# A change to a kernel

A Trainium2 kernel in Tile. Each change is traced through the code before it is run; then its result is given, and at the end why.

## The inputs

From the reference program:

~~~python
kernel_name = 'mk_macaron_d2_jaxref_r8_47e290'
~~~

The reference program's inputs, by name, type and shape:

~~~text
L0_attn_x: float32 [2, 1024, 128]
L0_attn_W_qkv: float32 [384, 128]
L0_attn_b_qkv: float32 [384]
L0_ffn_Win: float32 [128, 64]
L0_ffn_bin_: float32 [64]
L0_ffn_W1: float32 [64, 16]
L0_ffn_b1: float32 [64, 16]
L0_ffn_W2: float32 [64, 16]
L0_ffn_b2: float32 [64]
L0_ffn_Wout: float32 [64, 128]
L0_ffn_bout: float32 [128]
L1_attn_Wi_f: float32 [772, 128]
L1_attn_conv_w_f: float32 [512, 1, 4]
L1_attn_conv_b_f: float32 [512]
L1_attn_dt_bias_f: float32 [4]
L1_attn_A_log_f: float32 [4]
L1_attn_D_f: float32 [4]
L1_attn_norm_w_f: float32 [256]
L1_attn_Wo_f: float32 [128, 256]
L1_attn_Wi_b: float32 [772, 128]
L1_attn_conv_w_b: float32 [512, 1, 4]
L1_attn_conv_b_b: float32 [512]
L1_attn_dt_bias_b: float32 [4]
L1_attn_A_log_b: float32 [4]
L1_attn_D_b: float32 [4]
L1_attn_norm_w_b: float32 [256]
L1_attn_Wo_b: float32 [128, 256]
L1_ffn_gate_w: float32 [8, 128]
L1_ffn_w1: float32 [8, 128, 448]
L1_ffn_w2: float32 [8, 448, 128]
L1_ffn_w3: float32 [8, 128, 448]
~~~

## The kernel

This version passes the check below. Parts that the changes do not touch are left out, as marked.

~~~python
import math
from contextlib import ExitStack
from functools import partial
from itertools import chain
import numpy as np
import concourse.bass as bass
import concourse.tile as tile
from concourse import mybir
F32 = mybir.dt.float32
F32R = mybir.dt.float32r
I32 = mybir.dt.int32
AF = mybir.ActivationFunctionType
ALU = mybir.AluOpType
AX = mybir.AxisListType
PSUM = bass.MemoryType.PSUM
DRAM = bass.MemoryType.DRAM
B, T, D = 2, 1024, 128
NB = T // 128
E, CAP = 8, 320
NSLOT = E * CAP
FBS = (128, 128, 128, 64)
YB = 107
HOT = (6, 7)
WARM = 0
LOP = "PP"
KSE = "VAPP"
CHAIN = 3
NACT = 6
JORD = (4, 0, 5, 1, 6, 2, 7, 3)
EPS = 1e-5
SCALE = 1.0 / math.sqrt(8.0)
BOUND = 40.0
LG = "11"
RD = "11"
YF = "00"
YA = "00"
HP = "00"
AHEAD, CVP, LB, LC, SIDE0, SIDE = 1, 1, 1, 2, 4, 1
BUFS = dict(**{"as": 2}, raw=2, yg=3, rd=3, L=2, cth=1, xdt=2, xde=2, zs=2, ym=3, H=2, yT=2, xb=2, Gm=2, avs=1, o=2, mxq=1, sh=1, shh=1, shl=1)
SLOTS = (dict(xT="0", xn="1", cc="237"), dict(xT="4", xn="5", cc="689", r="68", sg="9", P="012374"))
E0 = dict(M="012345")
G1 = dict(A="6", B="7")
E1 = dict(M=("234567", "234567", "23567"))
L0 = dict(C="0", Q="1", T="1", R="2", Z="2", Y="3")
L1 = dict(C="4", Q="5", T="5", R="6", Z="6", Y="7")
H0 = dict(A="1")
H1 = dict(A="5")
P1 = dict(A="7")
F0 = dict(M="0123456")
F1 = dict(M=("01234567", "01234567", "01234567", "012345"), O="67")
def _bc(ap, shape):
    return ap.broadcast_to(shape)
class Net:
    def __init__(self, ctx, tc, I, out, stages=6):
        self.tc, self.nc, self.I, self.out, self.stages = tc, tc.nc, I, out, stages
        ec = ctx.enter_context
        pool = lambda st, name, **k: st.enter_context(tc.tile_pool(name=name, bufs=1, reuse_waits="tile", **k))
        self.cst = ec(tc.tile_pool(name="cst", bufs=1))
        self.sm = ec(tc.tile_pool(name="sm", bufs=2))
        self.dr = ec(tc.tile_pool(name="dr", bufs=1, space=DRAM))
        self.wp = pool(ctx, "wp")
        k4 = pool(ctx, "k4")
        A = ExitStack()
        self.big = pool(A, "att")
        with ExitStack() as S:
            self.ps, self.k4 = pool(S, "psA", space=PSUM), pool(S, "k4A")
            self.phase((dict(t="0123456789abc"),) * 2, False, A="012", B="34567")
            self.setup()
            self.run(self.ffn0(0, weights=self.ffnw))
            if stages > 1:
                self.attw()
                self.run(self.qkv(0))
            else:
                self.run(self.ffn0(1))
        self.k4 = k4
        if stages > 1:
            self.md = self.big2 = pool(A, "att2")
            with ExitStack() as S:
                self.ps = pool(S, "psB", space=PSUM)
                self.phase((dict(t="0123456"),) * 2, True, A="0", B="0")
                self.prep(0, 0)
                self.guard(0)
                self.attn(0, chain(self.clear(), self.ffn0(1), self.qkv(1)))
                self.prep(1, 0)
                self.guard(1)
                self.attn(1, self.early())
        A.close()
        P = ExitStack()
        self.ps = pool(P, "psC", space=PSUM)
        self.phase(SLOTS, False)
        self.big, self.mw, self.md = pool(ctx, "rest"), pool(ctx, "mw"), pool(ctx, "mdB")
        if stages > 3:
            self.moew()
        self.lnact = True
        pre = self.moe_pre if stages > 3 else None
        if stages > 2:
            self.go(1, G1, self.ffn0(1, pre))
        if stages > 3:
            self.go(0, E0, self.moe(0))
        if stages > 4:
            self.mambaw()
            self.go(1, E1, self.moe(1))
            self.banks[2:] = L0, L1
            self.go(0, H0, self.prelude(0))
            self.banks[1] = H1
            post = (lambda b, hot: [self.moe_pre(b, h, hot, True) for h in range(2)]) if stages > 5 else lambda b, hot: []
            self.mamba(0, [self.prelude(1)])
            self.banks[0] = H0
            self.mamba(1, post(0, ()))
            if stages > 5:
                self.go(1, P1, chain(*post(1, HOT)))
        elif stages > 3:
            self.go(0, {}, self.gather(0))
            self.go(1, E1, chain(self.moe(1), self.gather(1)))
        for b, f in enumerate((F0, F1)):
            if stages > 5:
                self.go(b, f, self.moe(b, HOT if b else ()))
                if b == 0:
                    self.go(b, f, self.gather(b))
            self.go(b, f, self.store(b))
        P.close()
    def go(self, b, banks, gen):
        self.banks[b] = banks
        for _ in gen:
            pass
    def store(self, b):
        for i in range(NB):
            self.nc.sync.dma_start(self.out[b, i * 128 : (i + 1) * 128, :], self.x[b][:, i, :])
            yield 0.2
    def early(self):
        if self.stages > 2:
            yield from self.ffn0(0, self.moe_pre if self.stages > 3 else None)
    def phase(self, slots, shadow, **banks):
        self.slots, self.shadow, self.banks, self.turn = slots, shadow, [banks, banks, {}, {}], {}
        self.wide = slots is SLOTS
        self.lnact = False
    @staticmethod
    def run(gen):
        for _ in gen:
            pass
    def pt(self, b, role, shape, name):
        q = self.banks[b].get(role) or self.banks[b]["M"]
        if not isinstance(q, str):
            q = q[min(self.step // 2, len(q) - 1)]
        k = self.turn[q] = self.turn.get(q, -1) + 1
        return self.ps.tile(shape, F32, name=name, tag="p" + q[k % len(q)], bufs=1)
    def t4(self, b, shape, name, role="t", dt=F32):
        q = self.slots[b].get(role) or self.slots[b]["t"]
        k = self.turn["s" + q] = self.turn.get("s" + q, -1) + 1
        c = q[k % len(q)]
        return (self.md if c in "789" and self.wide else self.k4).tile(shape, dt, name=name, tag="s" + c, bufs=1)
    def t1(self, b, shape, name, tag, dt=F32):
        return self.md.tile(shape, dt, name=name, tag=f"{tag}{b}", bufs=BUFS[tag])
    def ts(self, shape, name, b=0, dt=F32):
        n = math.prod(shape[1:])
        tag, bufs = ("ts1", 8) if n == 1 else ("ts16", 10) if n <= 16 else ("ts", 12)
        return self.sm.tile(shape, dt, name=name, tag=f"{tag}{b}", bufs=bufs)
    def ctile(self, name, shape, dt=F32):
        return self.cst.tile(shape, dt, name=name, tag=name)
    def cload(self, name, q=None, pool=None):
        ap = self.I[name]
        t = (pool or self.cst).tile(list(ap.shape), F32, name="c_" + name, tag="c_" + name)
        (q or self.nc.sync).dma_start(t, ap)
        return t
    def setup(self):
        nc, I = self.nc, self.I
        self.x, self.rt, self.lnout, self.lnh, self.ms, self.xc, self.cnt, self.sc, self.hot = [], {}, {}, {}, {}, {}, {}, {}, {}
        for b in range(B):
            self.x.append(self.ctile(f"x{b}", [128, NB, D]))
        self.loadx(0)
        self.fpk = self.wp.tile([128, 4, D], F32, name="fpk", tag="W2")
# ... lines 172 to 195 left out
        self.Xd = [self.dr.tile([NSLOT, D], F32, name=f"Xd{b}", tag=f"Xd{b}") for b in range(B)]
        self.vwd = self.dr.tile([len(HOT) * 2 * NB, 128], F32, name="vwd", tag="vwd")
        self.Yd = [self.dr.tile([NSLOT, D], F32, name=f"Yd{b}", tag=f"Yd{b}") for b in range(B)]
        self.gate = self.cload("gate", nc.scalar)
    def loadx(self, b):
        for h in range(2):
            rows = self.I["x"][b, h * 512 : (h + 1) * 512].rearrange("(i p) d -> p i d", p=128)
            self.nc.sync.dma_start(self.x[b][:, h * 4 : h * 4 + 4, :], rows)
    def warm(self):
        nc = self.nc
        z = self.t4(0, [128, 512], "z", dt=mybir.dt.bfloat16)
        nc.vector.memset(z, 0.0)
        for _ in range(WARM):
            nc.tensor.matmul(self.pt(0, "B", [128, 512], "pw"), z[:, 0:128], z, start=True, stop=True)
    def ffnw(self):
# ... lines 211 to 215 left out
        self.V = self.wp.tile([128, 8, D], F32, name="V", tag="W4")
# ... lines 217 to 231 left out
    def clear(self):
        nc = self.nc
        zz = self.t4(0, [128, 1024], "zz")
        nc.gpsimd.memset(zz, 0.0)
        for b in range(B):
            v = self.Xd[b].rearrange("(p r) d -> p (r d)", p=128)
            for s in range(0, 2560, 512):
                nc.sync.dma_start(v[:, s : s + 512], zz[:, 0:512])
            yield 1.0
    def mambaw(self):
        nc, I = self.nc, self.I
        self.wz = self.wp.tile([128, 512], F32, name="wz", tag="W2")
        nc.sync.dma_start(self.wz, I["wz"])
        nc.gpsimd.tensor_scalar(self.wz, self.wz, 0.5, 0.0, ALU.mult, ALU.add)
        self.wx = self.wp.tile([128, 2, 4, 128], F32, name="wx", tag="W4")
# ... lines 247 to 257 left out
        hb = self.mw.tile([128, 2, 8], F32, name="hb", tag="hb")
        nc.sync.dma_start(hb, I["headp"].partition_broadcast(128))
        self.dtb = hb[:, 0, :]
        self.Abc = self.mw.tile([128, 8], F32, name="Abc", tag="Abc")
# ... lines 262 to 264 left out
        self.Dg = self.mw.tile([128, 4, 128], F32, name="Dg", tag="Dg")
        for j in range(4):
            nc.gpsimd.tensor_scalar(self.Dg[:, j, :], self.ident, dc[:, j : j + 1], 0.0, ALU.mult, ALU.add)
        kr = self.mw.tile([128, 256], F32R, name="kr", tag="kr")
        kc = self.t1(1, [128, 256], "kc", "xdt")
        nc.sync.dma_start(kc, I["kmask"])
        nc.vector.tensor_copy(kr, kc)
        self.Kr = (kr[:, 0:128], kr[:, 128:256])
    def ln(self, b, h, half=False):
        nc = self.nc
        x = self.x[b]
        if self.lnh.get(b) is None:
            small = lambda name, w, n: self.sm.tile([128, NB] + w, F32, name=name, tag=f"{name}{b}", bufs=n)
            self.lnh[b] = small("st", [6], 2), small("mv", [2], 2), small("ve", [], 2), small("rs", [], 2), small("nm", [], 2)
            xT = None if half else self.t4(b, [128, T], "xT", "xT")
            self.lnout[b] = self.t4(b, [128, NB, D], "xn", "xn"), xT
            st, mv, ve, rs, nm = self.lnh[b]
        else:
            st, mv, ve, rs, nm = self.lnh[b]
            self.lnh[b] = None
        xn, xT = self.lnout[b]
        q = slice(h * 4, h * 4 + 4)
        for i in range(h * 4, h * 4 + 4):
            nc.vector.bn_stats(st[:, i, :], x[:, i, :])
            nc.vector.bn_aggr(mv[:, i, :], st[:, i, :])
        nc.vector.tensor_scalar(ve[:, q], mv[:, q, 1], EPS, None, ALU.add)
        nc.gpsimd.tensor_tensor(rs[:, q], ve[:, q], self.nhalf[:, q], ALU.pow)
        nc.vector.scalar_tensor_tensor(nm[:, q], mv[:, q, 0], -1.0, rs[:, q], ALU.mult, ALU.mult)
        for i in range(h * 4, h * 4 + 4):
            if not self.shadow and (i % 2 or self.lnact):
                nc.scalar.activation(xn[:, i, :], x[:, i, :], AF.Identity, bias=nm[:, i : i + 1], scale=rs[:, i : i + 1])
            else:
                nc.vector.tensor_scalar(xn[:, i, :], x[:, i, :], rs[:, i : i + 1], nm[:, i : i + 1], ALU.mult, ALU.add)
        yield 2.0
        pt = self.pt(b, "A", [128, 512], "pt")
        for i in range(4):
            nc.tensor.transpose(pt[:, i * 128 : (i + 1) * 128], xn[:, h * 4 + i, :], self.ident)
        if half:
            xT = self.lnout[b, h] = self.t1(b, [128, 512], "xTh", "L") if self.wide else self.t4(b, [128, 512], "xTh")
        else:
            xT = self.lnout[b, h] = xT[:, h * 512 : (h + 1) * 512]
        (nc.scalar.copy if h == 0 and not self.shadow else nc.vector.tensor_copy)(xT, pt)
        yield 1.0
    def proj(self, b, w, xT, n):
        ps = self.pt(b, "B", [128, 512], "proj")
        self.nc.tensor.matmul(ps, w, xT[:, n * 512 : (n + 1) * 512], start=True, stop=True)
        return ps
    def ffn0(self, b, then=None, weights=None):
        nc = self.nc
        for n in range(2):
            yield from self.ln(b, n)
        if weights:
            weights()
        fb = self.fbias[1 if self.shadow else 0]
        for n in range(2):
            xs = self.x[b][:, n * 4 : n * 4 + 4, :]
            nc.gpsimd.tensor_tensor(xs, xs, _bc(fb.unsqueeze(1), [128, 4, D]), ALU.add)
        xn, xT = self.lnout[b]
        x = self.x[b].rearrange("p i d -> p (i d)")
        for n in range(2):
            ps = self.proj(b, self.win2, xT, n)
            sg = self.t4(b, [128, 2, 512], "sg", "sg")
            s2 = sg[:, 0]
# ... lines 328 to 341 left out
            else:
# ... lines 343 to 345 left out
                def outs(r, w, last=False):
                    for i in range(4):
                        q = slice(i * 128, (i + 1) * 128)
                        nc.tensor.matmul(po[:, i, :], r[:, q], w, start=first[0], stop=last and i == 3)
                        first[0] = False
                for k, j in enumerate(JORD):
# ... lines 352 to 359 left out
                    if j < 8 - CHAIN:
                        outs(rj, self.V[:, j, :])
                    elif g is None:
                        g = sg[:, 1]
                        nc.vector.tensor_scalar(g, rj, self.w2c[:, j : j + 1], None, ALU.mult)
# ... lines 365 to 370 left out
            if then:
                yield from then(b, n)
    def attw(self):
        nc = self.nc
        self.wqkv = self.cload("wqkv", nc.scalar, self.big)
        self.bqk = self.cload("bqk", nc.scalar, self.big)
        self.bv = self.big.tile([128, D], F32, name="bv", tag="bv")
        nc.scalar.dma_start(self.bv, self.I["bv"].partition_broadcast(128))
        self.cs = self.cload("rope", nc.sync, self.big)
        qk = self.big.tile([128, 3, T], F32R, name="qk", tag="qk")
# ... lines 381 to 384 left out
        self.vaug = [self.big.tile([128, NB, 168], F32, name=f"va{b}", tag=f"va{b}") for b in range(B)]
# ... lines 386 to 388 left out
        self.shift = [self.dr.tile([32, T], F32, name=f"shift{b}", tag=f"shift{b}") for b in range(B)]
# ... lines 390 to 393 left out
    def flag(self):
# ... lines 395 to 409 left out
        fl = self.sm.tile([1, 1], I32, name="fl", tag="fl", bufs=1)
        nc.vector.tensor_scalar(fl, bm, (BOUND / (SCALE * (D + 1))) ** 2, None, ALU.is_gt)
        self.rv = nc.values_load(fl[0:1, 0:1], min_val=0, max_val=1)
    def qkv(self, b):
        nc = self.nc
        for n in range(2):
            yield from self.ln(b, n)
        xn, xT = self.lnout[b]
        hl = [[self.big.tile([128, T], F32R, name="hl", tag="hl", bufs=8) for _ in range(2)] for _ in range(2)]
        for n in range(2):
            sl = slice(n * 512, (n + 1) * 512)
            for t in (1, 0):
                hi, lo = hl[t]
                r = self.t4(b, [128, 2, 512], "r01")
                for c in range(2):
                    pp = self.proj(b, self.wqkv[:, 2 * t + c, :], xT, n)
                    nc.vector.scalar_tensor_tensor(
                        r[:, c], pp, self.bqk[:, 2 * t + c : 2 * t + c + 1], self.cs[:, c, sl], ALU.add, ALU.mult
# ... lines 428 to 438 left out
        for n in range(2):
            pv = self.pt(b, "B", [128, 4, D], "pv")
            for i in range(4):
                q = n * 4 + i
                nc.tensor.matmul(pv[:, i, :], xT[:, q * 128 : (q + 1) * 128], self.wqkv[:, 4, :], start=True, stop=True)
                nc.vector.tensor_add(
                    va[:, q, 0:144].rearrange("p (h c) -> p h c", c=9)[:, :, 0:8],
# ... lines 446 to 449 left out
    def guard(self, b):
        nc, tc = self.nc, self.tc
        with tc.If(self.rv > 0):
            if True:
                q, k = (self.t4(b, [128, T], "rot") for _ in range(2))
                for r, (hi, lo) in zip((q, k), self.split[b]):
                    nc.vector.tensor_add(r, hi, lo)
                mxq = self.t1(b, [128, 16, NB], "mxq", "mxq")
                qm = self.t4(b, [128, T], "qm")
                for h in range(16):
                    nc.vector.tensor_scalar(qm, q, self.headm[:, h : h + 1], None, ALU.mult)
                    for i in range(NB):
                        mh = self.ts([128, 2], "mh")
                        for n in range(2):
# ... lines 464 to 474 left out
                for h in range(16):
                    for t, s in enumerate((shh, shl)):
                        nc.sync.dma_start(
                            self.shift[b][2 * h + t, :].rearrange("(i q) -> i q", q=128),
                            s.bitcast(F32)[h * NB : (h + 1) * NB, :],
                        )
    def prep(self, b, hg):
# ... lines 482 to 489 left out
        kS = self.big2.tile([128, 4, T], F32R, name="kS", tag="kS", bufs=2)
# ... lines 491 to 498 left out
    def shifts(self, b, hg):
        self.nc.sync.dma_start(self.ready[0].bitcast(F32)[96:104, :], self.shift[b][hg * 8 : hg * 8 + 8, :])
        return self.ready
    def attn(self, b, side):
        nc, tc = self.nc, self.tc
        va = self.vaug[b]
        S = {0: self.shifts(b, 0)}
        U = [(hg, n, kb) for hg in range(4) for n in range(2) for kb in range(NB)]
        P, av = {}, {}
        def scores(u):
            hg, n, kb = U[u]
            qS, kS = S[hg]
            P[u] = self.big2.tile([128, 4, 512], F32, name="P", tag="P", bufs=2)
            for pr in range(2):
                sc = self.ps.tile([128, 2, 512], F32, name="sc", tag="p2", bufs=3)
# ... lines 514 to 522 left out
        def values(u):
            hg, n, kb = U[u]
            if kb == 0:
                av[hg, n] = self.ps.tile([128, 512], F32, name="av", tag="av", bufs=1)
            p = P.pop(u)
            for h in range(4):
                c0 = (hg * 4 + h) * 9
                nc.tensor.matmul(
# ... lines 531 to 533 left out
                    start=(kb == 0),
                    stop=(kb == NB - 1),
                    tile_position=(0, h * 32),
                )
# ... lines 538 to 541 left out
        def finish(u):
            hg, n, kb = U[u]
            avs = av.pop((hg, n))
            pT = self.ps.tile([128, 2, 512], F32, name="pT", tag="p2", bufs=3)
# ... lines 546 to 548 left out
            rin = self.sm.tile([128, 4, 4, 1], F32, name="rin", tag="rin", bufs=2)
# ... lines 550 to 555 left out
        with tc.manual_schedule(engines={mybir.EngineType.PE, mybir.EngineType.Activation}):
            for u in range(len(U) + 2):
                if u < len(U):
                    hg, n, kb = U[u]
                    if n == 0 and kb == 2 and hg < 3:
                        self.prep(b, hg + 1)
                        S[hg + 1] = self.shifts(b, hg + 1)
                    scores(u)
                if 0 <= u - 1 < len(U):
                    values(u - 1)
                if u >= 2 and U[u - 2][2] == NB - 1:
                    finish(u - 2)
        with tc.high_priority(offset=tc.cur_priority - p0):
            self.run(side)
    def moew(self):
        nc = self.nc
        self.w13h, self.w13l = [], []
        self.w2 = self.big.tile([128, E, 4, D], F32, name="w2", tag="w2")
# ... lines 574 to 576 left out
        for e in range(E):
            t = self.big.tile([128, 2, 896], F32R, name="w13", tag=f"w13{e}")
            h, l = t[:, 0], t[:, 1]
            for k, c0 in enumerate(range(0, 896, 256)):
                c1 = min(c0 + 256, 896)
                raw = self.t1(1, [128, c1 - c0], "raw", ("xdt", "xde", "zs")[(4 * e + k) % 3])
                nc.sync.dma_start(raw, self.I["w13"][:, e, c0:c1])
                hk, lk = h[:, c0:c1], l[:, c0:c1]
# ... lines 585 to 589 left out
                else:
# ... lines 591 to 593 left out
                    nc.vector.tensor_sub(lk, raw, hk.bitcast(F32))
            self.w13h.append(h), self.w13l.append(l)
    def route(self, b, h, hot):
        lim = float(hot[0] * CAP if hot else NSLOT)
        nc = self.nc
        xT = self.lnout[b, h]
        sh3 = [128, 4, E]
        pl = self.pt(b, "A", sh3, "pl")
        for i in range(4):
            nc.tensor.matmul(pl[:, i, :], xT[:, i * 128 : (i + 1) * 128], self.gate, start=True, stop=True)
        st = lambda name, shape=sh3, dt=F32: self.ts(shape, name, b, dt)
        mx = st("lmx", [128, 4, 1])
        nc.vector.tensor_reduce(mx, pl, AX.X, ALU.max)
# ... lines 607 to 616 left out
        desc = self.desc.rearrange("p (i e) -> p i e", e=E)
        ohs, ms = [], []
        cur = p
        for k in range(2):
# ... lines 621 to 628 left out
            nc.vector.tensor_tensor(oh, eq, _bc(mm, sh3), ALU.is_equal)
            ohs.append(oh), ms.append(m)
            if k == 0:
                cur = st("p2")
                nc.vector.scalar_tensor_tensor(cur, oh, -2.0, p, ALU.mult, ALU.add)
        small = lambda name, w, dt=F32, n=1: self.sm.tile([128] + w, dt, name=name, tag=f"{name}{b}", bufs=n)
        if h == 0:
            self.rt[b] = small("ix", [2, NB], I32), small("ixg", [2, NB], I32), small("wk", [2, NB])
            self.hot[b] = small("dk", [2, NB]), small("mk", [2, NB])
            self.cnt[b] = small("cnt", [E, 4])
        ix, ixg, wk = self.rt[b]
        M = st("M", [128, E, 4])
# ... lines 641 to 668 left out
        nc.vector.tensor_copy(ixg[:, :, q], dg)
        if hot:
            dk, mk = self.hot[b]
            nc.gpsimd.tensor_copy(dk[:, :, q], d)
            for k in range(2):
                nc.gpsimd.tensor_scalar(mk[:, k, q], ms[k].rearrange("p i o -> p (i o)"), 0.5, 0.0, ALU.mult, ALU.add)
            dw = st("dw", [128, 2, 4])
        else:
# ... lines 677 to 679 left out
        for k in range(2):
            nc.vector.tensor_mul(wk[:, k, q], d[:, k], ms[k].rearrange("p i o -> p (i o)"))
        yield 1.0
    def onehot(self, b, hot):
        nc = self.nc
        dk, mk = self.hot[b]
        vw = self.ts([128, len(hot), 2, NB], "vw", b)
        for n, e in enumerate(hot):
            a = self.ts([128, 2, NB], "hota", b)
            nc.vector.tensor_scalar(a, dk, float(e * CAP), None, ALU.is_ge)
            nc.vector.scalar_tensor_tensor(a, dk, float((e + 1) * CAP), a, ALU.is_lt, ALU.mult)
            for c, m in enumerate((dk, mk)):
                t = self.ts([128, 2, NB], "hott", b)
                nc.vector.tensor_mul(t, a, m)
                nc.vector.tensor_add(vw[:, n, c, :], t[:, 0], t[:, 1])
        w = len(hot) * 2 * NB
        pv = self.pt(b, "M", [w, 128], "pvw")
        nc.tensor.transpose(pv, vw.rearrange("p n c i -> p (n c i)"), self.ident)
        row = self.t1(b, [w, 128], "vwT", "yT")
        nc.vector.tensor_copy(row, pv)
        nc.sync.dma_start(self.vwd, row)
        rows = self.vwd.rearrange("(n c h i) t -> n c h (i t)", n=len(hot), c=2, h=2)
        P = self.P = {e: [self.t4(b, [YB, T], "P", "P") for _ in range(3)] for e in hot}
        loads = [(n, h) for n in range(len(hot)) for h in range(2)]
        vu = {}
        def load(n, h):
            vu[n, h] = [self.t1(0, [YB, 512], "vb", tag) for tag in ("rd", "L")]
            for c, t in enumerate(vu[n, h]):
                nc.sync.dma_start(t, rows[n, c, h].partition_broadcast(YB))
        load(*loads[0])
        yield
        for k, (n, h) in enumerate(loads):
            v, u = vu[n, h]
            if k + 1 < len(loads):
                load(*loads[k + 1])
            for j in range(3):
                o = P[hot[n]][j][:, h * 512 : (h + 1) * 512]
                ins = nc.vector.tensor_scalar(o, v, self.slot[:YB, n, j : j + 1], None, ALU.is_equal)
                self.tc.keep_in_program_order(ins)
                nc.gpsimd.tensor_mul(o, o, u)
                yield
    def moe_pre(self, b, h, hot=(), full=False):
        nc, tc = self.nc, self.tc
        yield from self.ln(b, h, not full)
        yield from self.route(b, h, hot)
        xn = self.lnout[b][0]
        ix = self.rt[b][0]
        if h == 0:
            self.sc[b] = []
        for i in range(h * 4, h * 4 + 4):
            for k in range(2):
                ins = nc.gpsimd.indirect_dma_start(
                    out=self.Xd[b],
                    out_offset=bass.IndirectOffsetOnAxis(ap=ix[:, k, i : i + 1], axis=0),
                    in_=xn[:, i, :],
                    in_offset=None,
                    bounds_check=NSLOT - 1,
                    oob_is_err=False,
                )
                for q in self.sc[b]:
                    tc.declare_no_dep(ins.ins, q.ins, reason="the rows of a scatter are disjoint")
                self.sc[b].append(ins)
            yield 2.2
    def moe(self, b, hot=()):
        nc = self.nc
        xs, gs = {}, {}
        def mm(ps, e, c0, n=128):
            w = slice(c0, c0 + n)
            wh, wl, (xh, xl) = self.w13h[e], self.w13l[e], xs[e]
            nc.tensor.matmul(ps, wh[:, w], xh, start=True, stop=False)
            nc.tensor.matmul(ps, wh[:, w], xl, start=False, stop=False)
            nc.tensor.matmul(ps, wl[:, w], xh, start=False, stop=True)
        def gated(th, u, p1, p3):
            nc.scalar.activation(th, p1, AF.Tanh)
            nc.vector.scalar_tensor_tensor(u, th, 1.0, p3, ALU.add, ALU.mult)
            nc.vector.tensor_mul(u, u, p1)
        def block(e, f):
            p1, p3 = self.pt(b, "M", [128, CAP], "ph1"), self.pt(b, "M", [128, CAP], "ph3")
            mm(p1, e, (0, 128, 512)[f])
            mm(p3, e, (256, 384, 640)[f])
            u = self.t1(b, [128, CAP], "u", ("xdt", "xde", "zs")[f])
            gated(self.t1(b, [128, CAP], "th", "ym"), u, p1, p3)
            gs.setdefault(e, []).append(u)
        def tail(e):
            p = self.pt(b, "M", [128, CAP], "pht")
            mm(p, e, 768)
            th = self.t1(b, [128, CAP], "th", "ym")
            if e % 2 == 0:
                gs["t"] = self.t1(b, [128, CAP], "u", "H")
            u = gs["t"]
            gs[e].append(u)
            r, q = slice(64 * (e % 2), 64 * (e % 2) + 64), slice(64 - 64 * (e % 2), 128 - 64 * (e % 2))
            gated(th[r], u[r], p[r], p[q])
        self.step = 0
        self.xload(b, 0, xs)
        side = self.onehot(b, hot) if hot else iter(())
        for e in range(E):
            self.step = e
            block(e, 0)
            if e != 1:
                next(side, None)
            yield 1.4
            if e > 0:
                self.yout(b, e - 1, gs, hot)
            if hot and e == hot[0]:
                yield from self.gather(b)
            if e < E - 1:
                self.xload(b, e + 1, xs)
            yield 2.0
            for f in (1, 2):
                block(e, f)
                if e > 0:
                    next(side, None)
                yield 1.4
            tail(e)
            yield 0.7
        self.yout(b, E - 1, gs, hot)
        if hot:
            for h in range(2):
                xs = self.x[b][:, h * 4 : h * 4 + 4, :]
                nc.vector.tensor_add(xs, xs, self.acc[h])
        yield 4.0
    def gather(self, b, blocks=range(NB)):
        nc = self.nc
        Yd = self.Yd[b]
        ix, ixg, wk = self.rt[b]
        for i in blocks:
            for k in range(2):
                yg = self.t1(b, [128, D], "yg", "yg")
                nc.gpsimd.indirect_dma_start(
                    out=yg,
                    out_offset=None,
                    in_=Yd,
                    in_offset=bass.IndirectOffsetOnAxis(ap=ixg[:, k, i : i + 1], axis=0),
                    bounds_check=NSLOT - 1,
                    oob_is_err=False,
                )
                xi = self.x[b][:, i, :]
                nc.vector.scalar_tensor_tensor(xi, yg, wk[:, k, i : i + 1], xi, ALU.mult, ALU.add)
            yield 2.2
    def xload(self, b, e, xs):
# ... lines 821 to 834 left out
        xs[e] = xh, xl
    def yout(self, b, e, gs, hot=()):
        nc = self.nc
        Yd = self.Yd[b]
        py = self.pt(b, "X", [YB, 3, D], "py")
# ... lines 840 to 854 left out
        nc.scalar.copy(y, py)
        if e in hot:
            if e == hot[0]:
                self.acc = [self.pt(b, "O", [128, 4, D], "acc") for _ in range(2)]
            for h in range(2):
                for i in range(4):
                    for j in range(3):
                        q = h * 512 + i * 128
                        nc.tensor.matmul(
                            self.acc[h][:, i, :],
                            self.P[e][j][:, q : q + 128],
                            y[:, j, :],
                            start=(e == hot[0] and i + j == 0),
                            stop=(e == hot[-1] and i == 3 and j == 2),
                        )
            return
# ... lines 871 to 873 left out
    def conv(self, d, qt, xT):
        nc = self.nc
        W = T // 4
        cc = self.t4(d, [128, 4, W], "cc", "cc")
        t0 = qt * W
        edge = qt == (0 if d == 0 else 3)
        w0, wn = (t0, W) if edge else (t0 - 3 if d == 0 else t0, W + 3)
        o0 = t0 - w0
        for j in range(4):
            ps = self.pt(2 + d, "C", [128, wn], "pcv")
            nc.tensor.matmul(ps, self.wx[:, d, j, :], xT[:, w0 : w0 + wn], start=True, stop=True)
            c = cc[:, j, :]
            cw = self.convw[:, d, j]
            nc.scalar.activation(c, ps[:, o0 : o0 + W], AF.Identity, bias=self.convb[:, d, j], scale=cw[:, 3:4])
            for k in range(3):
                s = 3 - k
                if not edge:
                    o, i_ = c, ps[:, 3 - s : 3 - s + W] if d == 0 else ps[:, s : s + W]
                elif d == 0:
                    o, i_ = c[:, s:], ps[:, : W - s]
                else:
                    o, i_ = c[:, : W - s], ps[:, s:W]
                nc.vector.scalar_tensor_tensor(o, i_, cw[:, k : k + 1], o, ALU.mult, ALU.add)
            if j % 2:
                th = self.t1(d, [128, 2, W], "cth", "rd")
                c = cc[:, j - 1 : j + 1, :]
                nc.scalar.activation(th, c, AF.Tanh)
                nc.vector.scalar_tensor_tensor(c, th, 1.0, c, ALU.add, ALU.mult)
        return cc
    def steps(self, b, n):
        nc, sm = self.nc, self.sm
        xT = self.lnout[b][1]
        sh = [128, NB, 8]
        mt = lambda name, shape, dt=F32: sm.tile(shape, dt, name=name, tag=f"{name}{b}", bufs=1)
        if self.ms.get(b) is None:
            self.ms[b] = mt("dt", sh), mt("dAs", [128, NB, 2, 8]), mt("ee", [128, 3, 2, NB, 4])
        dt, dAs, ee = self.ms[b]
        hh = [128, 4, 8]
        dA, dAr = self.ts(hh, "dA", b), self.ts(hh, "dAr", b, F32R)
        k = slice(n * 4, n * 4 + 4)
        pd = self.pt(b, "A", hh, "pd")
        for i in range(4):
            c = n * 4 + i
            nc.tensor.matmul(pd[:, i, :], xT[:, c * 128 : (c + 1) * 128], self.wdt, start=True, stop=True)
        v = self.ts(hh, "dv", b)
        nc.vector.tensor_tensor(v, pd, _bc(self.dtb.unsqueeze(1), hh), ALU.add)
        yield 1.0
        a = self.ts(hh, "da", b)
        nc.vector.scalar_tensor_tensor(a, v, -1.0, v, ALU.mult, ALU.max)
        e = self.ts(hh, "de", b)
        nc.scalar.activation(e, a, AF.Exp, scale=-1.0)
        z = self.ts(hh, "dz", b)
        nc.vector.tensor_scalar(z, e, 2.0, None, ALU.add)
        nc.vector.reciprocal(z, z)
        nc.vector.tensor_mul(z, z, e)
        w = self.ts(hh, "dw", b)
        nc.vector.tensor_mul(w, z, z)
        q = self.ts(hh, "dq", b)
        nc.vector.tensor_scalar(q, w, 2.0 / 15.0, None, ALU.mult)
        for m in (13, 11, 9, 7, 5, 3):
            nc.vector.scalar_tensor_tensor(q, q, 2.0 / m, w, ALU.add, ALU.mult)
        nc.vector.scalar_tensor_tensor(q, q, 2.0, z, ALU.add, ALU.mult)
        nc.vector.scalar_tensor_tensor(dt[:, k], v, 0.0, q, ALU.max, ALU.add)
        nc.vector.tensor_tensor(dA, dt[:, k], _bc(self.Abc.unsqueeze(1), hh), ALU.mult)
        nc.vector.tensor_copy(dAr, dA)
        nc.gpsimd.tensor_copy(dAs[:, k, 0, :], dAr.bitcast(F32))
        nc.vector.tensor_sub(dAs[:, k, 1, :], dA, dAr.bitcast(F32))
        yield 4.0
        pc = self.pt(b, "A", [128, 3, 2, 4, 4], "pc")
        for d in range(2):
            r = dA[:, :, 4 * d : 4 * d + 4]
            nc.tensor.matmul(pc[:, 0, d], self.Ule if d == 0 else self.Lge, r, start=True, stop=True)
            nc.tensor.matmul(pc[:, 1, d], self.Kr[d].bitcast(F32), r, start=True, stop=True)
            nc.tensor.matmul(pc[:, 2, d], self.ones, r, start=True, stop=True)
        for j in range(3):
            nc.scalar.activation(ee[:, j, :, k, :], pc[:, j], AF.Exp)
        for d in range(2):
            nc.vector.tensor_mul(ee[:, 1, d, k], ee[:, 1, d, k], dt[:, k, 4 * d : 4 * d + 4])
        yield 1.0
    def rates(self, d, a, msk):
        four = [128, 4, 128]
        if RD[d] == "1":
            rd = self.t1(d, four, "rd", "rd")
            s = self.t1(d, [128, 4], "as", "as")
            self.nc.gpsimd.tensor_add(s, a[:, 0], a[:, 1])
            self.nc.gpsimd.tensor_tensor(rd, _bc(msk.unsqueeze(1), four), _bc(s.unsqueeze(2), four), ALU.mult)
            return [(self.Kr[d].bitcast(F32), rd)]
        rds = []
        for q in range(2):
            rd = self.t1(d, four, "rd", "rd", F32R)
            self.nc.gpsimd.tensor_tensor(rd, _bc(msk.unsqueeze(1), four), _bc(a[:, q].unsqueeze(2), four), ALU.mult)
            rds.append((self.Kr[d], rd))
        return rds
    def prelude(self, b):
        self.ms[b] = None
        for h in (1, 0):
            yield from self.gather(b, range(h * 4 + 3, h * 4 - 1, -1))
            yield from self.ln(b, h)
            yield from self.steps(b, h)
    def mamba(self, b, sides):
        nc = self.nc
        sides = chain(*sides)
        xT = self.lnout[b][1]
        dt, dAs, ee = self.ms[b]
        xc = [{}, {}]
        s4 = [128, 4, 64]
        H = [None, None]
        A, Bs = {}, {}
        def on(flags, d):
            return flags[d] == "1"
        def ch(i, d):
            return i if d == 0 else NB - 1 - i
        def part_a(i, d):
            ci = ch(i, d)
            x0, x1, Bc, Cc = (xc[d][ci // 2][:, j, (ci % 2) * 128 : (ci % 2 + 1) * 128] for j in range(4))
            pt = self.pt(2 + d, "Q", [128, 512], "ptm")
            for j, s in enumerate((x0, x1, Bc)):
                nc.tensor.transpose(pt[:, j * 128 : (j + 1) * 128], s, self.ident)
            nc.tensor.matmul(pt[:, 384:512], Bc, Cc, start=True, stop=True)
            xb = self.t1(d, [128, 384], "xb", "xb")
            nc.scalar.copy(xb, pt[:, 0:384])
            msk = self.Ule if d == 0 else self.Lge
            Gm = self.t1(d, [128, 1, 128], "Gm", "Gm")
            nc.vector.tensor_mul(Gm[:, 0, :], pt[:, 384:512], msk)
            four = [128, 4, 128]
            rds = self.rates(d, dAs[:, ci, :, 4 * d : 4 * d + 4], msk)
            pD = self.pt(2 + d, "R", [128, 512], "pD")
            for q, (kr, rd) in enumerate(rds):
                nc.tensor.matmul(pD, kr, rd.rearrange("p h t -> p (h t)"), start=(q == 0), stop=(q == len(rds) - 1))
            L = self.t1(d, [128, 4, 128], "L", "L")
            nc.scalar.activation(L.rearrange("p h t -> p (h t)"), pD, AF.Exp)
            (nc.gpsimd if on(LG, d) else nc.vector).tensor_tensor(L, L, _bc(Gm, [128, 4, 128]), ALU.mult)
            xt = xb[:, 0:256].rearrange("p (h c) -> p h c", h=4)
            bch = lambda ap: _bc(ap.unsqueeze(2), s4)
            xdt = self.t1(d, s4, "xdt", "xdt")
            for h in range(4):
                nc.scalar.activation(xdt[:, h], xt[:, h], AF.Copy, scale=dt[:, ci, 4 * d + h : 4 * d + h + 1])
            xde = self.t1(d, s4, "xde", "xde")
            nc.gpsimd.tensor_tensor(xde, xt, bch(ee[:, 1, d, ci]), ALU.mult)
            A[i, d] = L, xb, xdt, xde, x0, x1, Cc
        def part_b(i, d):
            ci = ch(i, d)
            L, xb, xdt, xde, x0, x1, Cc = A.pop((i, d))
            fl = lambda t: t.rearrange("p h c -> p (h c)")
            bch = lambda ap: _bc(ap.unsqueeze(2), s4)
            pz = self.pt(2 + d, "Z", [128, 2, 256], "pzh")
            nc.tensor.matmul(pz[:, 0], xT[:, ci * 128 : (ci + 1) * 128], self.wz[:, d * 256 : (d + 1) * 256], start=True, stop=True)
            zs = self.t1(d, [128, 256], "zs", "zs")
            nc.scalar.activation(zs, pz[:, 0], AF.Tanh)
            nc.vector.scalar_tensor_tensor(zs, zs, 1.0, pz[:, 0], ALU.add, ALU.mult)
            py = self.pt(2 + d, "Y", [128, 2, 4, 64], "pym")
            for j, xj in enumerate((x0, x1)):
                nc.tensor.matmul(py[:, 0, 2 * j : 2 * j + 2, :], xj, self.Dg[:, 2 * d + j, :], start=(j == 0), stop=False)
            for h in range(4):
                nc.tensor.matmul(py[:, 0, h, :], L[:, h, :], xdt[:, h, :], start=False, stop=(h == 3))
            y = self.t1(d, s4, "ym", "ym")
            if i > 0:
                nc.tensor.matmul(fl(py[:, 1]), Cc, fl(H[d]), start=True, stop=True)
                if on(YA, d):
                    for h in range(4):
                        nc.scalar.activation(y[:, h], py[:, 1, h], AF.Copy, scale=ee[:, 0, d, ci, h : h + 1])
                else:
                    nc.vector.tensor_tensor(y, py[:, 1], bch(ee[:, 0, d, ci]), ALU.mult)
                nc.vector.tensor_add(y, y, py[:, 0])
            else:
                nc.scalar.copy(y, py[:, 0])
            if i < NB - 1:
                nc.tensor.matmul(pz[:, 1], xb[:, 256:384], fl(xde), start=True, stop=not (on(HP, d) and i > 0))
                Hn = self.t1(d, s4, "H", "H")
                if i == 0:
                    nc.vector.tensor_copy(fl(Hn), pz[:, 1])
                else:
                    nc.gpsimd.tensor_tensor(Hn, H[d], bch(ee[:, 2, d, ci]), ALU.mult)
                    if on(HP, d):
                        nc.tensor.matmul(pz[:, 1], self.ident, fl(Hn), start=False, stop=True)
                        nc.scalar.copy(fl(Hn), pz[:, 1])
                    else:
                        nc.vector.tensor_add(fl(Hn), fl(Hn), pz[:, 1])
                H[d] = Hn
            yf = fl(y)
            (nc.gpsimd if on(YF, d) else nc.vector).tensor_tensor(yf, yf, zs, ALU.mult)
            ss = self.ts([128, 1], "ss", d)
            nc.scalar.activation(fl(py[:, 0]), yf, AF.Square, accum_out=ss)
            rs = self.ts([128, 1], "rsm", d)
            nc.vector.tensor_scalar(ss, ss, 4.0 / 256.0, 4.0 * EPS, ALU.mult, ALU.add)
            nc.gpsimd.tensor_tensor(rs, ss, self.nhalf[:, 0:1], ALU.pow)
            Bs[i, d] = yf, rs
        def part_c(i, d):
            ci = ch(i, d)
            yf, rs = Bs.pop((i, d))
            pT = self.pt(2 + d, "T", [128, 3, 128], "pTm")
            for j in range(2):
                nc.tensor.transpose(pT[:, j, :], yf[:, j * 128 : (j + 1) * 128], self.ident)
            yT = self.t1(d, [128, 2, 128], "yT", "yT")
            nc.scalar.copy(yT, pT[:, 0:2, :])
            for j in range(2):
                nc.tensor.matmul(pT[:, 2, :], yT[:, j, :], self.wo[:, d, j, :], start=(j == 0), stop=(j == 1))
            xi = self.x[b][:, ci, :]
            nc.vector.scalar_tensor_tensor(xi, pT[:, 2, :], rs, xi, ALU.mult, ALU.add)
        S = [(i, d) for i in range(NB) for d in (1, 0)]
        def cv(i, d):
            if i < NB:
                q = ch(i, d) // 2
                xc[d][q] = self.conv(d, q, xT)
        for i in range(0, 2 * AHEAD, 2):
            for d in (1, 0):
                cv(i, d)
        for k in range(len(S) + LC):
            if 0 <= k - LC:
                part_c(*S[k - LC])
            if 0 <= k - LB < len(S):
                part_b(*S[k - LB])
            if k < len(S):
                i, d = S[k]
                part_a(i, d)
                if i % 2 == CVP:
                    cv(i - i % 2 + 2 * AHEAD, d)
            if k >= SIDE0 and k % SIDE == 0:
                next(sides, None)
        self.run(sides)
def _consts():
    f = np.float32
    i = np.arange(128)
    k, m = i[:, None], i[None, :]
    ident = (k == m).astype(f)
    ule = (k <= m).astype(f)
    lge = (k >= m).astype(f)
    kgt = (k > m).astype(f)
    klt = (k < m).astype(f)
    um1 = ule - 1
    ones = np.ones((128, 128), f)
    headm = (k // 8 == np.arange(16)[None, :]).astype(f)
    scanm = np.broadcast_to((np.arange(32) % 4 != 0).astype(f), (128, 32))
    desc = np.broadcast_to((8 - np.arange(32) % 8).astype(f), (128, 32))
    soff = np.broadcast_to(((np.arange(32) // 4) * CAP - 1).astype(f), (128, 32))
    row = np.where(i < 96, (i % 32) // 8, np.where(i < 104, (i - 96) // 2, 9))
    hsel = (row[:, None] == np.arange(4)[None, :]).astype(f)
    s0 = np.array([0, YB, CAP - YB])
    slot = np.array(HOT)[None, :, None] * CAP + s0[None, None, :] + i[:, None, None]
    slot[: 3 * YB - CAP, :, 2] = -1
    slot = slot.reshape(128, 6).astype(f)
    return np.concatenate([kgt, klt], 1), np.concatenate([ident, ule, lge, um1, ones, headm, scanm, desc, soff, hsel, slot], 1)
def _rope():
    f = np.float32
    freqs = (f(1.0) / np.power(f(10000.0), np.arange(0, 8, 2, dtype=f) / f(8))).astype(f)
    ang = (np.arange(T, dtype=f)[:, None] * freqs[None, :]).astype(f)
    cos, sin = np.cos(ang).astype(f), np.sin(ang).astype(f)
    ch = np.arange(128)
    i = (ch % 8) // 2
    c = cos[:, i].T
    s = sin[:, i].T * np.where(ch % 2 == 0, f(-1), f(1))[:, None]
    return np.stack([c, s], 1).astype(f)
def _arrays(inp):
    g = {k: np.asarray(v) for k, v in inp.items()}
    A = {}
# ... lines 1129 to 1132 left out
    A["win2"] = np.concatenate([Win, Win], 1)
    two = lambda a: np.concatenate([a[:, :8], a[:, 8:]], 0)
    b = g["L0_ffn_bin_"][:, None]
    b2 = g["L0_ffn_b2"][:, None]
# ... lines 1137 to 1167 left out
    A["wdt"] = np.concatenate([w[768:].T for w in Wi], 1)
    cv = []
    for s in "fb":
        w = g[f"L1_attn_conv_w_{s}"].reshape(4, 128, 4)
        c = g[f"L1_attn_conv_b_{s}"].reshape(4, 128, 1)
        cv.append(np.concatenate([w, c], 2).transpose(1, 0, 2))
    A["mconv"] = np.stack(cv, 1)
    A["normw"] = np.stack([g[f"L1_attn_norm_w_{s}"].reshape(2, 128).T for s in "fb"], 1)
    A["wo"] = np.stack([g[f"L1_attn_Wo_{s}"].T.reshape(2, 128, 128).transpose(1, 0, 2) for s in "fb"], 1)
# ... lines 1177 to 1179 left out
def build(nc, arrays, stages=6):
    I = {
        k: nc.dram_tensor(f"in_{k}_dram", v.shape, mybir.dt.from_np(v.dtype), kind="ExternalInput").ap()
        for k, v in arrays.items()
    }
    out = nc.dram_tensor("out_0_dram", (B, T, D), F32, kind="ExternalOutput").ap()
    with tile.TileContext(nc, schedule_with_timeline_sim=True) as tc, ExitStack() as ctx:
        Net(ctx, tc, I, out, stages)
def kernel(**inputs):
    import concourse.bacc as bacc
    from concourse.bass_utils import run_bass_kernel_spmd
    A = _arrays(inputs)
    nc = bacc.Bacc("TRN2", target_bir_lowering=False, num_devices=1)
    build(nc, A)
    r = run_bass_kernel_spmd(nc, [{f"in_{k}_dram": v for k, v in A.items()}], core_ids=[0])
    return r.results[0]["out_0_dram"]
~~~

## The check

Each version is built for the chip and then run in the instruction-level simulator with its race detector on. The run must end, and the outputs must be finite and agree with the reference within bounds. A version can fail by a data race, a semaphore race, a deadlock, NaN or inf, wrong values, a read of memory that it has not written, or a refusal by the build. The simulator fills memory that was never written with NaN and refuses most reads of bytes that still belong to an earlier tile. Tile gives a tile its slot at its first write; tiles of one tag take their slots in the order in which the code first writes them, while other ready work may be reordered; a deadlock over slots is found when the kernel is built. The race detector takes semaphore waits and drains, with what follows from them, as order. Queue order serves between TensorE's matmuls and transposes, except in the row-tile case below; on another engine it does not order a compute instruction's write after an earlier compute instruction's read, whatever the distance. It also counts as data races, when nothing orders them, two engines on one PSUM bank and 32-partition quadrant, reads included; two matmuls from different row tiles of one tiling mode into one bank and quadrant; and two Pool instructions in which different Q7 cores both read or both write the same 16 partitions, the cores being counted from each operand's start partition. A wait on an engine's compute instruction covers its earlier compute instructions. Most reads of SBUF or PSUM bytes last written under another tensor's name are refused, padding included.

## Change 1, to the kernel above

~~~diff
--- before.py
+++ after.py
@@ -35,7 +35,9 @@
 YF = "00"
 YA = "00"
 HP = "00"
-AHEAD, CVP, LB, LC, SIDE0, SIDE = 1, 1, 1, 2, 4, 1
+AHEAD, CVP, LB, LC = 1, 1, 2, 4
+TICKS = 1
+PRE1=26
 BUFS = dict(**{"as": 2}, raw=2, yg=3, rd=3, L=2, cth=1, xdt=2, xde=2, zs=2, ym=3, H=2, yT=2, xb=2, Gm=2, avs=1, o=2, mxq=1, sh=1, shh=1, shl=1)
 SLOTS = (dict(xT="0", xn="1", cc="237"), dict(xT="4", xn="5", cc="689", r="68", sg="9", P="012374"))
 E0 = dict(M="012345")
@@ -43,7 +45,7 @@
 E1 = dict(M=("234567", "234567", "23567"))
 L0 = dict(C="0", Q="1", T="1", R="2", Z="2", Y="3")
 L1 = dict(C="4", Q="5", T="5", R="6", Z="6", Y="7")
-H0 = dict(A="1")
+H0 = dict(A="0")
 H1 = dict(A="5")
 P1 = dict(A="7")
 F0 = dict(M="0123456")
@@ -103,12 +105,9 @@
             self.banks[2:] = L0, L1
             self.go(0, H0, self.prelude(0))
             self.banks[1] = H1
-            post = (lambda b, hot: [self.moe_pre(b, h, hot, True) for h in range(2)]) if stages > 5 else lambda b, hot: []
-            self.mamba(0, [self.prelude(1)])
-            self.banks[0] = H0
-            self.mamba(1, post(0, ()))
+            self.scan(stages > 5)
             if stages > 5:
-                self.go(1, P1, chain(*post(1, HOT)))
+                self.go(1, P1, self.post(1, HOT))
         elif stages > 3:
             self.go(0, {}, self.gather(0))
             self.go(1, E1, chain(self.moe(1), self.gather(1)))
@@ -970,12 +969,12 @@
             yield from self.gather(b, range(h * 4 + 3, h * 4 - 1, -1))
             yield from self.ln(b, h)
             yield from self.steps(b, h)
-    def mamba(self, b, sides):
-        nc = self.nc
-        sides = chain(*sides)
-        xT = self.lnout[b][1]
-        dt, dAs, ee = self.ms[b]
-        xc = [{}, {}]
+    def post(self, b, hot=()):
+        for h in range(2):
+            yield from self.moe_pre(b, h, hot, True)
+    def scan(self, post):
+        nc = self.nc
+        xc = {}
         s4 = [128, 4, 64]
         H = [None, None]
         A, Bs = {}, {}
@@ -983,9 +982,10 @@
             return flags[d] == "1"
         def ch(i, d):
             return i if d == 0 else NB - 1 - i
-        def part_a(i, d):
+        def part_a(b, i, d):
+            dt, dAs, ee = self.ms[b]
             ci = ch(i, d)
-            x0, x1, Bc, Cc = (xc[d][ci // 2][:, j, (ci % 2) * 128 : (ci % 2 + 1) * 128] for j in range(4))
+            x0, x1, Bc, Cc = (xc[b, d, ci // 2][:, j, (ci % 2) * 128 : (ci % 2 + 1) * 128] for j in range(4))
             pt = self.pt(2 + d, "Q", [128, 512], "ptm")
             for j, s in enumerate((x0, x1, Bc)):
                 nc.tensor.transpose(pt[:, j * 128 : (j + 1) * 128], s, self.ident)
@@ -1010,10 +1010,11 @@
                 nc.scalar.activation(xdt[:, h], xt[:, h], AF.Copy, scale=dt[:, ci, 4 * d + h : 4 * d + h + 1])
             xde = self.t1(d, s4, "xde", "xde")
             nc.gpsimd.tensor_tensor(xde, xt, bch(ee[:, 1, d, ci]), ALU.mult)
-            A[i, d] = L, xb, xdt, xde, x0, x1, Cc
-        def part_b(i, d):
+            A[b, i, d] = L, xb, xdt, xde, x0, x1, Cc
+        def part_b(b, i, d):
+            ee, xT = self.ms[b][2], self.lnout[b][1]
             ci = ch(i, d)
-            L, xb, xdt, xde, x0, x1, Cc = A.pop((i, d))
+            L, xb, xdt, xde, x0, x1, Cc = A.pop((b, i, d))
             fl = lambda t: t.rearrange("p h c -> p (h c)")
             bch = lambda ap: _bc(ap.unsqueeze(2), s4)
             pz = self.pt(2 + d, "Z", [128, 2, 256], "pzh")
@@ -1057,10 +1058,10 @@
             rs = self.ts([128, 1], "rsm", d)
             nc.vector.tensor_scalar(ss, ss, 4.0 / 256.0, 4.0 * EPS, ALU.mult, ALU.add)
             nc.gpsimd.tensor_tensor(rs, ss, self.nhalf[:, 0:1], ALU.pow)
-            Bs[i, d] = yf, rs
-        def part_c(i, d):
+            Bs[b, i, d] = yf, rs
+        def part_c(b, i, d):
             ci = ch(i, d)
-            yf, rs = Bs.pop((i, d))
+            yf, rs = Bs.pop((b, i, d))
             pT = self.pt(2 + d, "T", [128, 3, 128], "pTm")
             for j in range(2):
                 nc.tensor.transpose(pT[:, j, :], yf[:, j * 128 : (j + 1) * 128], self.ident)
@@ -1070,27 +1071,40 @@
                 nc.tensor.matmul(pT[:, 2, :], yT[:, j, :], self.wo[:, d, j, :], start=(j == 0), stop=(j == 1))
             xi = self.x[b][:, ci, :]
             nc.vector.scalar_tensor_tensor(xi, pT[:, 2, :], rs, xi, ALU.mult, ALU.add)
-        S = [(i, d) for i in range(NB) for d in (1, 0)]
-        def cv(i, d):
-            if i < NB:
+        S = [(b, i, d) for b in range(B) for i in range(NB) for d in (1, 0)]
+        def cv(k):
+            if k < len(S):
+                b, i, d = S[k]
                 q = ch(i, d) // 2
-                xc[d][q] = self.conv(d, q, xT)
-        for i in range(0, 2 * AHEAD, 2):
-            for d in (1, 0):
-                cv(i, d)
+                xc[b, d, q] = self.conv(d, q, self.lnout[b][1])
+        sides = [self.prelude(1)]
+        def tick():
+            for _ in range(TICKS):
+                if sides and next(sides[0], None) is None:
+                    sides.pop(0)
+        for k in range(0, 4 * AHEAD, 4):
+            cv(k)
+            cv(k + 1)
         for k in range(len(S) + LC):
+            if k == PRE1:
+                for g in sides:
+                    self.run(g)
+                sides = []
             if 0 <= k - LC:
                 part_c(*S[k - LC])
+                if k - LC == len(S) // 2 - 1 and post:
+                    sides.append(self.post(0))
+                    self.banks[0] = H0
             if 0 <= k - LB < len(S):
                 part_b(*S[k - LB])
             if k < len(S):
-                i, d = S[k]
-                part_a(i, d)
+                part_a(*S[k])
+                i = S[k][1]
                 if i % 2 == CVP:
-                    cv(i - i % 2 + 2 * AHEAD, d)
-            if k >= SIDE0 and k % SIDE == 0:
-                next(sides, None)
-        self.run(sides)
+                    cv(k - 2 * (i % 2) + 4 * AHEAD)
+            tick()
+        for g in sides:
+            self.run(g)
 def _consts():
     f = np.float32
     i = np.arange(128)
~~~

### Trace

1. The diff, hunk by hunk.
- Constants: `LB, LC` go from 1, 2 to 2, 4. `SIDE0, SIDE` go. `TICKS = 1` and `PRE1=26` come.
- `H0`: role A moves from PSUM tag p1 to p0.
- `__init__`: two `mamba` calls become one `self.scan(stages > 5)`. `post` becomes a method.
- `post` and the `scan` header: `xc` is keyed by batch, and `H`, `A`, `Bs` are shared by both batches.
- `part_a`, `part_b`, `part_c`: each takes `b`, and `ms[b]` and `lnout[b]` are looked up at call time.
- Driver: `S` has 2·8·2 = 32 entries. `cv(k)` indexes `S`. `tick()` advances `prelude(1)` and later `post(0)`. A flush stands at `k == PRE1`.

2. Bank move in `H0`. p0 also carries `L0`'s `C="0"`. Each `pt` tile has bufs=1 and a short life: the `pcv` reads end inside `conv`, and the `pt`, `pd`, `pc` reads end inside one generator step. No tile of p0 stays open across a yield in `steps`: `pd` is read by `v` before the first yield, and `pc` by the Exps before the last. This place closes.

3. Does the deeper lag exhaust a tag? Per direction, part_a runs every second k. At trip k the order is part_c(k-4), part_b(k-2), part_a(k). For one d, part_b(k-2) consumes the previous `L`, `xb`, `xdt`, `xde` before part_a(k) makes new ones, so one set is live against bufs=2. `ym` is made in part_b and released in part_c two trips later; part_c is emitted first, so one is live against 3. `cc` rotates over three tags: the next tile is made at i odd while part_b of that i is pending, so two are live. Lines that free a slot always precede the write that wants it, and no slot cycle appears.

4. Does state leak between batches through `H`? For b=1, i=0, part_b skips the `i > 0` branch and sets `Hn` by `tensor_copy`, so `H[d]` is overwritten before any read. The leak is excluded.

5. Does batch 0 stay intact until the scan is done with it? The last part_b of batch 0 (index 15) is emitted at k=17 and the last part_c at k=19. `post(0)` is appended at k=19 after that part_c, so its `ln(0, ...)`, which replaces `lnout[0]`, comes afterwards. No early replacement occurs.

6. When is `prelude(1)` traced? Yields per half: `gather` over 4 blocks gives 4; `ln` gives 2.0 and 1.0; `steps` gives 1.0, 4.0, 1.0. That is 9 per half and 18 in all, with h=1 first. None of these yields is None, so `is None` pops only at exhaustion. One tick is run at the end of each trip, so before the body of trip k exactly k ticks have run. Reached by tick:
- 1 to 4: gather of blocks 7 to 4.
- 5, 6: `ln` h=1, with `xT[:, 512:1024]` written by tick 6.
- 7, 8, 9: `steps` n=1, filling indices 4 to 7 of `dt`, `dAs`, `ee`.
- 10 to 13: gather of blocks 3 to 0.
- 14, 15: `ln` h=0, with `xT[:, 0:512]` written in tick 15.
- 16: `pd` and `v` for n=0.
- 17: `dt[:, 0:4]` and `dAs[:, 0:4]`.
- 18: `ee[:, j, :, 0:4, :]`.

7. The first batch-1 convolutions. i is odd at k=14 and 15, and `cv(k - 2 + 4)` gives cv(16) and cv(17). cv(16) is (1, 0, 1): ch=7, q=3, columns 768 to 1023, written by tick 6. cv(17) is (1, 0, 0): ch=0, q=0, columns 0 to 255, requested at k=15 after 15 ticks, and tick 15 is the one that writes them. The margin is nil, yet the order holds.

8. The first batch-1 part_a calls. At k=16, (1, 0, 1) has ci=7; `dt`, `dAs` and `ee` at index 7 are written by ticks 8 and 9. At k=17, (1, 0, 0) has ci=0, with 17 ticks run. `dAs[:, 0, ...]` and `dt[:, 0, ...]` came in tick 17, so `rates` and the `xdt` activations are served. Next is `nc.gpsimd.tensor_tensor(xde, xt, bch(ee[:, 1, d, ci]), ALU.mult)`, which reads `ee[:, 1, 0, 0]`.

9. Who writes `ee[:, 1, 0, 0]` of batch 1 before that line? The writers are `nc.scalar.activation(ee[:, j, :, k, :], pc[:, j], AF.Exp)` and the following `tensor_mul`. With n=0 they belong to tick 18, which is run at the end of trip k=17, after part_a. The n=1 call covered only `k = slice(4, 8)`. `prelude` set `ms[1] = None`, so this `ee` is a fresh tile.

10. Can the flush, another write or the scheduler save it? `if k == PRE1` runs at k=26, nine trips late. Tag `ee1` has bufs=1 in the `sm` pool, and `steps` of batch 1 runs nowhere else, so no earlier tile filled those bytes in the printed code. Tile takes dependencies from traced order: the read precedes the Exp, so it gets no wait on it, and the later write is instead held behind the read. Reordering cannot put the Exp first.

11. The consequence. The Pool multiply for chunk 0, forward, batch 1, takes 4 values on each of 128 partitions that nothing has written. The simulator holds NaN there, and `xde` would carry it through `pz[:, 1]` into `H[0]` and every later forward chunk. At k=18 and after, 18 ticks have run, so the remaining `ee` reads are served.

12. Weighing. Slots, banks, `xT` timing and `H` close. One fault is certain on every schedule: at k=17 `ee[:, 1, 0, 0]` is read one tick before its producer is traced. It is not a race, since the later write waits for the read. The first thing met should be the read of never-written bytes, with NaN as its follow-on and the main rival label.

Verdict before the run: it reads memory that it has not written, or goes out of bounds (chance of passing: 4 in 100).

### Result

The version read memory that it had not written, or went out of bounds.

~~~text
RuntimeError: Attempt to read data for sbuf tensor ee_7693 (id: 1061) accessed memory that's uninitialized
~~~

## Trying a fix

Step 9 found it: tensor ee_7693 (id 1061) is batch 1's `ee`, and chunk 0 is read at k=17 before tick 18 writes it. The repair must complete `prelude(1)` before that `part_a`; the existing flush does so at 17, which `PRE1=26` missed.

~~~diff
--- before.py
+++ after.py
@@ -38,5 +38,5 @@
 AHEAD, CVP, LB, LC = 1, 1, 2, 4
 TICKS = 1
-PRE1=26
+PRE1 = 17
 BUFS = dict(**{"as": 2}, raw=2, yg=3, rd=3, L=2, cth=1, xdt=2, xde=2, zs=2, ym=3, H=2, yT=2, xb=2, Gm=2, avs=1, o=2, mxq=1, sh=1, shh=1, shl=1)
 SLOTS = (dict(xT="0", xn="1", cc="237"), dict(xT="4", xn="5", cc="689", r="68", sg="9", P="012374"))
~~~

The flush at the head of k=17 runs the eighteenth prelude step, so both `ee` halves and the scale by `dt` precede `part_a(1, 0, 0)`. Convolutions and the k=16 reads already had their producers. `post(0)`, appended at k=19, is no longer flushed at 26 but interleaves to the end; its left-out route lines could hold a PSUM or `ts` slot across a yield. The earlier kernel interleaved the same work, so that risk looks small. Chance of passing: 85 in 100.

The patched version passed the check.

The run confirms the cure in the simulator; the patched version was not run on a chip. The patch adds only the early trace of the eighteenth prelude step, and keeps `TICKS = 1`, the merged list and the lag. It gives up the flush of `post(0)` at 26: the remainder now goes on by ticks, and the run after the loop takes only what they leave. The try's words "interleaves to the end" are not established: the printed yields of `post(0)` come to 14, trips 19 to 35 give 17 ticks, and only further yields in the left-out lines of `route` could carry it past the loop. The slot risk in `route`, a guess at left-out lines, brought no failure. The p0 move in `H0` passed with the rest and is not proven alone.

## Why change 1 failed

The deciding rule is Tile's: it takes dependencies from the order in which the code issues the accesses, so a read traced before its writer gets no wait on it. The original kernel was protected because `mamba(0, [self.prelude(1)])` ended in `self.run(sides)` before `mamba(1, ...)` started. A chip would be harmed: by the code, `xde` would be scaled by leftover bytes, and the forward state would be built from it (not run).

The trace in hindsight. Step 9 decided it, with the tick table of step 6 and the read found in step 8; these hold on a recount. The patched version bears the table out: a flush one trip-end earlier than tick 18 was enough, with no other line changed.

The result settles the doubt of step 12 over the label: the simulator refused the read itself before any NaN spread. The pass also agrees with steps 2 and 3, that the bank move and the deeper lag meet no slot cycle in this program, though no run tested either alone.

To carry over. When a producer generator is advanced a fixed number of yields per trip of the loop that consumes it, count its yields up to each tile's write and compare them with the ticks run before the first read. Where the ticks fall short, a flush or enough more ticks before that read is a cure.
